# A change to a kernel

A Trainium2 kernel in Tile. Each change is traced through the code before it is run; then its result is given, and at the end why.

## The inputs

From the reference program:

~~~python
kernel_name = 'mk_conv_preact_d4_conv_nchw128_3db239'
~~~

The reference program's inputs, by name, type and shape:

~~~text
x: float32 [4, 128, 128, 128]
L0_conv_offset_w: float32 [27, 128, 3, 3]
L0_conv_offset_b: float32 [27]
L0_conv_weight: float32 [128, 128, 3, 3]
L1_conv_w3: float32 [16, 128, 5, 7]
L1_conv_w4: float32 [16, 16]
L1_conv_w5: float32 [128, 16]
L2_conv_pre_w: float32 [128]
L2_conv_pre_b: float32 [128]
L2_conv_post_w: float32 [128]
L2_conv_post_b: float32 [128]
L2_conv_dw_w: float32 [64, 1, 3, 3]
L2_conv_in_proj_w: float32 [256, 64]
L2_conv_conv_w: float32 [128, 1, 3, 3]
L2_conv_conv_b: float32 [128]
L2_conv_x_proj_w: float32 [4, 36, 128]
L2_conv_dt_w: float32 [4, 128, 4]
L2_conv_dt_b: float32 [4, 128]
L2_conv_A_logs: float32 [512, 16]
L2_conv_Ds: float32 [512]
L2_conv_out_norm_w: float32 [128]
L2_conv_out_norm_b: float32 [128]
L2_conv_out_proj_w: float32 [64, 128]
L3_conv_W: float32 [128, 128, 3, 3]
L3_conv_b: float32 [128]
~~~

## The kernel

This version passes the check below. Parts that the changes do not touch are left out, as marked.

~~~python
from contextlib import ExitStack
import numpy as np
import concourse.bass as bass
import concourse.tile as tile
from concourse import mybir
from concourse.masks import make_identity
from concourse._compat import with_exitstack
F32 = mybir.dt.float32
I32 = mybir.dt.int32
U32 = mybir.dt.uint32
AF = mybir.ActivationFunctionType
ALU = mybir.AluOpType
PSUM = bass.MemoryType.PSUM
DRAM = bass.MemoryType.DRAM
P = 128
H = 128
W = 128
HW = H * W
R = 4
N = R * W
NBLK = H // R
KK = 9
NST = 16
NDIR = 4
DTR = 4
HALF = P // 2
Q = 32
NG = 4
# ... lines 29 to 34 left out
ROWS = 16
BPS = ROWS // R
SB = 8
BPB = SB // R
# ... lines 39 to 49 left out
def row_span(y0, shift, top, rows=R):
    lo, hi = max(0, -(y0 + shift)), min(rows, H - (y0 + shift))
    if lo >= hi:
        return None
    return slice(lo, hi), slice(y0 + lo + shift - top, y0 + hi + shift - top)
def keep_order(tc, started):
    last = {}
    for ins in tc.nc.cur_bb.bb.instructions[started:]:
        before = last.get(ins.engine)
        if before is not None:
            tc.add_manual_dep(
                ins,
                before,
# ... lines 63 to 66 left out
def staged(n, steps):
    for t in range(n + max(lag for lag, _ in steps)):
        for lag, what in steps:
            if 0 <= t - lag < n:
                what(t - lag)
                yield (t + 1) / (n + max(lag for lag, _ in steps))
@with_exitstack
def conv_preact_kernel(ctx: ExitStack, tc: tile.TileContext, a: dict, nb: int):
    nc = tc.nc
    x_in, out = a["x"], a["out"]
    const = ctx.enter_context(tc.tile_pool(name="const", bufs=1))
    small = ctx.enter_context(tc.tile_pool(name="small", bufs=2))
    dram = ctx.enter_context(tc.tile_pool(name="dram", bufs=2, space=DRAM))
    hp = ctx.enter_context(tc.tile_pool(name="sch", bufs=4))
    bp = ctx.enter_context(tc.tile_pool(name="scb", bufs=2))
    sp = ctx.enter_context(tc.tile_pool(name="scp", bufs=2))
    pss = ctx.enter_context(tc.tile_pool(name="scps", bufs=1, space=PSUM))
    psb = ctx.enter_context(tc.tile_pool(name="bgps", bufs=1, space=PSUM))
    def load(pool, src, shape, name, **kw):
        t = pool.tile(shape, F32, name=name, **kw)
        nc.sync.dma_start(t, src)
# ... lines 88 to 93 stand in the diff
    nc.scalar.preload_act_table_set(LOG_EXP)
# ... lines 95 to 100 stand in the diff
    def col(i):
        return vec[:, i : i + 1]
    def eps_col(value, name):
        t = const.tile([P, 1], F32, name=name)
        nc.vector.memset(t, value)
        return t
    gn_eps = eps_col(GN_EPS, "gn_eps")
    pre_eps = eps_col(PRE_EPS, "pre_eps")
    out_eps = eps_col(OUT_EPS, "out_eps")
    minus = eps_col(-1.0, "minus")
    zero = const.tile([P, 2 * P], F32, name="zero")
    nc.vector.memset(zero, 0.0)
    xdt = load(const, a["xdt"], [DTR, NDIR, P], "xdt_sb")
    dtt = load(const, a["dtt"], [DTR, NDIR, P], "dtt_sb")
    wd = const.tile([P, NDIR, P], F32, name="wd")
    for k in range(NDIR):
# ... lines 117 to 119 left out
    neg_a = load(const, a["alog"], [P, NDIR, NST], "neg_a")
    nc.scalar.activation(neg_a, neg_a, AF.Exp)
    nc.vector.tensor_scalar_mul(neg_a, neg_a, -1.0)
    ds = const.tile([P, 1], F32, name="ds")
    nc.vector.reduce_sum(ds, vec[:, V_DS : V_DS + NDIR], axis=mybir.AxisListType.X)
    def blk(t, i):
        return t[:, i * N : (i + 1) * N]
    def rows_of(t, y, n):
        return t[:, y * W : (y + n) * W].rearrange("p (r w) -> p r w", w=W)
    def flat(t):
        return t.rearrange("p r w -> p (r w)")
    def rsqrt(dst, src, eps):
        nc.scalar.activation(dst, src, AF.Ln, bias=eps)
        nc.scalar.activation(dst, dst, AF.Exp, scale=-0.5)
    def gn_affine(stats):
# ... lines 135 to 141 left out
        nc.vector.scalar_tensor_tensor(e, d, d, mv[:, 1:2], ALU.mult, ALU.add)
# ... lines 143 to 147 left out
        nc.vector.scalar_tensor_tensor(sh, pm, -1.0, sc, ALU.mult, ALU.mult)
# ... lines 149 to 151 left out
    def image(name, parts=P):
        return dram.tile([parts, HW], F32, name=name)
    def layer0_table(st):
        xb = x_in[st["b"]].rearrange("c h w -> c (h w)")
        stats = new_stats(st["b"], 0)
        table = dram.tile([TW * TW, 4 * P], F32, name="table")
        tv = table.rearrange("(y x) (q c) -> y x q c", x=TW, q=4)
        xnd = image("xnd")
        with ExitStack() as s:
            lp = s.enter_context(tc.tile_pool(name="l0l", bufs=2))
            got = {}
            def fetch(j):
                got[j] = load(lp, xb[:, 2 * j * N : 2 * (j + 1) * N], [P, 2 * N], "xst", bufs=3)
            def measure(j):
                for i in range(2):
                    nc.vector.bn_stats(stats[:, 2 * j + i, :], blk(got[j], i))
            for f in staged(NBLK // 2, [(0, fetch), (2, measure)]):
                yield 0.25 * f
            sc, sh = gn_affine(stats)
            for y, q in ((0, 0), (H, 2)):
                dst = tv[y, :, q : q + 2, :].rearrange("x q c -> x (q c)")
                nc.sync.dma_start(dst[0:W], zero[0:W])
                nc.sync.dma_start(dst[W : W + 1], zero[0:1])
            for x, q, y in ((0, 0, 1), (W, 1, 1), (0, 2, 0), (W, 3, 0)):
                nc.sync.dma_start(tv[y : y + H, x, q, :], zero[:, 0:P])
            yield 0.25
            def fetch_block(i):
                got["x", i] = load(lp, blk(xb, i), [P, N], "xt", bufs=4)
# ... lines 180 to 186 stand in the diff
                    nc.tensor.transpose(
                        pt[:, r * P : (r + 1) * P], got["n", i][:, r * W : (r + 1) * W], ident
                    )
            def put(i):
                y = i * R
                gt = lp.tile([P, R, P], F32, name="gt")
# ... lines 193 to 203 stand in the diff
        table, xnd = st["table"], st["xn"]
        keep, stats_out = image("x1d"), new_stats(st["b"], 1)
        with ExitStack() as s:
            wp = s.enter_context(tc.tile_pool(name="l0w", bufs=1))
            ow = load(wp, a["ow"], [P, KK, Q], "ow_sb")
            ob = load(wp, a["ob"].partition_broadcast(P), [P, Q], "ob_sb")
            w0 = load(wp, a["w0"], [P, KK, P], "w0_sb")
            xbase = load(wp, a["xbase"], [P, KK], "xbase_sb")
            gp = s.enter_context(tc.tile_pool(name="l0g", bufs=5))
            pp = s.enter_context(tc.tile_pool(name="l0p", bufs=2))
            mp = s.enter_context(tc.tile_pool(name="l0m", bufs=1))
            def floor_weights(pos, tag):
                shape = [P, ROWS * KK]
                whole = mp.tile(shape, I32, name=f"whole{tag}")
                nc.vector.tensor_copy(whole, pos)
                low = mp.tile(shape, F32, name=f"low{tag}")
# ... lines 220 to 234 left out
            def fetch_strip(j):
                y0 = j * ROWS
                top, end = max(0, y0 - 1), min(H, y0 + ROWS + 1)
                xs = pp.tile([P, ROWS + 2, W], F32, name="xs", bufs=1)
                nc.sync.dma_start(xs[:, 0 : end - top, :], rows_of(xnd, top, end - top))
                ybase = pp.tile([P, ROWS, KK], F32, name="ybase")
                nc.sync.dma_start(ybase, a["ybase"][y0 : y0 + ROWS].partition_broadcast(P))
                got["s", j] = xs, ybase, top
            def positions(j):
                y0 = j * ROWS
# ... lines 245 to 248 left out
                for t, ty, tx in taps():
                    for q in range(BPS):
                        rs = row_span(y0 + q * R, ty, top)
                        if rs is not None:
                            (ro, rf), (co, cf) = rs, span(tx, W)
                            jobs[q].append((po3[q * Q : (q + 1) * Q, ro, co], ow[:, t, :], xs[:, rf, cf]))
                for n in range(KK):
                    for q in range(BPS):
                        if n < len(jobs[q]):
                            dst, wt, src = jobs[q][n]
                            nc.tensor.matmul(dst, wt, src, start=n == 0, stop=n == len(jobs[q]) - 1)
# ... lines 260 to 267 left out
                off = mp.tile([P, ROWS, Q], F32, name="off")
                nc.vector.tensor_tensor(
                    off,
                    pt.rearrange("p (n c) -> p n c", c=Q),
                    ob.unsqueeze(1).to_broadcast([P, ROWS, Q]),
# ... lines 273 to 275 left out
                nc.scalar.activation(mask, off[:, :, 18:27], AF.Exp, scale=-1.0)
                yield
                got_axis = []
                for axis in range(2):
                    pos = mp.tile([P, ROWS, KK], F32, name=f"pos{axis}")
                    nc.vector.tensor_scalar(
                        pos, off[:, :, axis:18:2], -MAX_OFF, MAX_OFF, ALU.max, ALU.min
                    )
                    base = ybase if axis == 0 else xbase.unsqueeze(1).to_broadcast([P, ROWS, KK])
                    nc.vector.tensor_tensor(pos, pos, base, ALU.add)
                    got_axis.append((yield from floor_weights(pos.rearrange("p r k -> p (r k)"), axis)))
# ... lines 287 to 294 left out
                nc.vector.scalar_tensor_tensor(hy, hy, float(TW), hx, ALU.mult, ALU.add)
# ... lines 296 to 305 left out
            def gather(n):
                i, k, j, q = where(n)
                if k == 0:
                    got["x", i] = load(pp, blk(xb, i), [P, N], "xres", bufs=3)
                idx = got["i", j][1]
                got["g", n] = g = gp.tile([P, R, 4, P], F32, name="g")
                for r in range(R):
                    m = (r * BPS + q) * KK + k
                    nc.gpsimd.indirect_dma_start(
# ... lines 315 to 317 left out
                        in_offset=bass.IndirectOffsetOnAxis(ap=idx[:, m : m + 1], axis=0),
                    )
            def weigh_low(n):
                i, k, j, q = where(n)
                wv, g = got["i", j][0], got["g", n]
                for r in range(R):
                    for c in range(3):
                        nc.scalar.activation(
                            g[:, r, c, :], g[:, r, c, :], AF.Copy, scale=wv[:, r, q, k, c : c + 1]
                        )
            def weigh(n):
                i, k, j, q = where(n)
                wv, g = got["i", j][0], got.pop(("g", n))
                nc.vector.tensor_tensor(
                    g[:, :, 3, :], g[:, :, 3, :],
                    wv[:, :, q, k, 3:4].to_broadcast([P, R, P]), ALU.mult,
# ... lines 334 to 337 left out
            def turn(n):
                v = got.pop(("v", n))
                got["t", n] = pst = bank(1 + n % 2, "pst")
                for r in range(R):
                    nc.tensor.transpose(pst[:, r * P : (r + 1) * P], v[:, r, :], ident)
            def copy(n):
                got["c", n] = smp = pp.tile([P, N], F32, name="smp")
                nc.scalar.copy(smp, got.pop(("t", n)))
            def project(n):
                i, k, j, q = where(n)
                if k == 0:
                    got["a", i] = bank(0, "acc")
                nc.tensor.matmul(got["a", i], w0[:, k, :], got.pop(("c", n)), start=k == 0, stop=k == KK - 1)
            def add(n):
                i, k, j, q = where(n)
                if k < KK - 1:
                    return
# ... lines 355 to 361 stand in the diff
            yield from ((0.0 for _ in positions(0)))
            steps = [(6, add), (5, copy), (0, gather), (2, weigh_low), (4, turn), (3, weigh), (5, project)]
            for t in range(total + 6):
                f = t / (total + 6)
                if t % per == per - BPS * 2 and t // per + 1 < H // ROWS:
                    fetch_strip(t // per + 1)
                for lag, what in steps:
                    if what is gather and t % per == per - BPS and t // per + 1 < H // ROWS:
                        yield from (f for _ in positions(t // per + 1))
# ... lines 371 to 376 stand in the diff
        x1d, stats = st["x1"], st["stats1"]
        keep, stats_out = image("x2d"), new_stats(st["b"], 2)
        with ExitStack() as s:
            wp = s.enter_context(tc.tile_pool(name="l1w", bufs=1))
            pp = s.enter_context(tc.tile_pool(name="l1p", bufs=2))
            w3 = load(wp, a["w3"], [P, 5, M], "w3_sb")
            w4 = load(wp, a["w4"], [16, M], "w4_sb")
            w5 = load(wp, a["w5"], [16, P], "w5_sb")
            pw = bank(0, "pw")
            nc.tensor.matmul(pw[0:M, 0:P], w4, w5, start=True, stop=True)
            w54 = wp.tile([M, P], F32, name="w54")
            nc.scalar.copy(w54, pw[0:M, 0:P])
            moved = []
            for n in range(2):
                t = wp.tile([M, SB, W], F32, name=f"moved{n}")
                nc.gpsimd.memset(t, 0.0)
                moved.append(t)
            sc, sh = gn_affine(stats)
            got = {}
            def strip(i):
                y0 = i // BPB * SB
                return max(0, y0 - 4), min(H, y0 + SB + 4)
            def fetch(i):
                if i % BPB == 0:
                    top, end = strip(i)
                    got["x", i // BPB] = xr = pp.tile([P, SB + 8, W], F32, name="xr")
                    nc.sync.dma_start(xr[:, 0 : end - top, :], rows_of(x1d, top, end - top))
            def normalise(i):
                j = i // BPB
                top, end = strip(i)
                if i % BPB == 0:
                    got["n", j] = pp.tile([P, SB + 8, W], F32, name="xn1", bufs=3)
                half = (end - top + 1) // 2
                o = slice(0, half) if i % BPB == 0 else slice(half, end - top)
                for y in range(o.start, o.stop, R):
                    sl = slice(y, min(y + R, o.stop))
                    nc.scalar.activation(
                        got["n", j][:, sl, :], got["x", j][:, sl, :], AF.Identity, bias=sh, scale=sc
                    )
            def rows_in(i):
                xn, top = got["n", i // BPB], strip(i)[0]
# ... lines 418 to 420 left out
                for n, (ky, (o, f)) in enumerate(use):
                    nc.tensor.matmul(
                        p1[:, o, :], w3[:, ky, :], xn[:, f, :], start=n == 0, stop=n == len(use) - 1
                    )
            def copy(i):
                j, q = divmod(i, BPB)
                if q == 0:
                    got["t", j] = pp.tile([M, SB, W], F32, name="t")
                nc.scalar.copy(got["t", j][:, q * R : (q + 1) * R, :], got.pop(("p", i)))
            def move(i):
                j, q = divmod(i, BPB)
                if q == BPB - 1:
                    for kx in range(7):
                        o, f = span(3 * kx - 9, W)
                        part = slice(kx * 16, (kx + 1) * 16)
                        nc.sync.dma_start(moved[j % 2][part, :, o], got["t", j][part, :, f])
            def fetch_block(i):
                got["r", i] = load(pp, blk(x1d, i), [P, N], "xr1", bufs=4)
            def columns_in(i):
                j, q = divmod(i, BPB)
                got["q", i] = p2 = bank(1, "p2")
                nc.tensor.matmul(
                    p2, w54, flat(moved[j % 2][:, q * R : (q + 1) * R, :]), start=True, stop=True
                )
            def add(i):
# ... lines 446 to 455 stand in the diff
        x2d, stats = st["x2"], st["stats2"]
        zd, yd = image("zd"), image("yd", HALF)
        urow, ucol = image("urow"), image("ucol")
        low = slice(0, HALF)
        with ExitStack() as s:
            wp = s.enter_context(tc.tile_pool(name="l2w", bufs=1))
            pp = s.enter_context(tc.tile_pool(name="l2p", bufs=2))
            inx = load(wp, a["inx"], [P, P], "inx_sb")
            inz = load(wp, a["inz"], [P, P], "inz_sb")
            convw = load(wp, a["convw"].partition_broadcast(P), [P, KK, P], "convw_sb")
            dww = load(wp, a["dww"], [P, KK], "dww_sb")
            yield 0.0
            diag = wp.tile([P, KK, HALF], F32, name="diag")
            for t in range(KK):
                nc.vector.tensor_mul(convw[:, t, :], convw[:, t, :], inx)
                nc.vector.tensor_scalar_mul(diag[:, t, :], ident[:, 0:HALF], dww[:, t : t + 1])
# ... lines 472 to 481 left out
            def fetch(i):
                if i < NBLK:
                    got["x", i] = load(pp, blk(x2d, i), [P, N], "xr2", bufs=4)
            def centre(i):
                got["d", i] = pd = bank(2, "pd2")
                nc.tensor.matmul(pd, cms, got.pop(("x", i)), start=True, stop=True)
            def square(i):
                pd = got.pop(("d", i))
# ... lines 490 to 496 left out
            def invert(i):
                rsqrt(got["s", i], got.pop(("v", i)), pre_eps)
            def scale(i):
                d = got["d", i]
                nc.gpsimd.tensor_mul(d, d, got.pop(("s", i)))
# ... lines 502 to 505 left out
            def affine(i):
                d = got.pop(("d", i)).rearrange("p (r w) -> p r w", w=W)
                jobs = [(i, slice(1, R + 1), slice(0, R))]
                if i > 0:
                    jobs.append((i - 1, slice(R + 1, R + 2), slice(0, 1)))
                if i + 1 < NBLK:
                    jobs.append((i + 1, slice(0, 1), slice(R - 1, R)))
                for m, to, of in jobs:
                    nc.scalar.activation(
                        window(m)[:, to, :], d[:, of, :], AF.Identity, bias=col(V_PREB), scale=col(V_PREW)
# ... lines 516 to 521 left out
                py3 = py[low].rearrange("p (r w) -> p r w", w=W)
                use = [(t, row_span(i * R, ty, i * R - 1), span(tx, W)) for t, ty, tx in taps()]
                use = [v for v in use if v[1] is not None]
                for n, (t, (ro, rf), (co, cf)) in enumerate(use):
                    first, final = n == 0, n == len(use) - 1
                    nc.tensor.matmul(px3[:, ro, co], convw[:, t, :], win[:, rf, cf], start=first, stop=final)
                    nc.tensor.matmul(py3[:, ro, co], diag[:, t, :], win[:, rf, cf], start=first, stop=final)
                    if n % 2:
                        yield
            def copy(i):
                j, q = divmod(i, BPB)
                if q == 0:
                    got["us", j] = pp.tile([P, SB, W], F32, name="u2")
                    got["zs", j] = pp.tile([P, SB, W], F32, name="z2")
                sl = slice(q * R, (q + 1) * R)
                nc.scalar.activation(
                    flat(got["us", j][:, sl, :]), got.pop(("u", i)), AF.Identity, bias=col(V_CONVB)
# ... lines 539 to 545 stand in the diff
            def finish_strip(i):
                j, q = divmod(i, BPB)
                z = got["zs", j]
                nc.scalar.copy(flat(z[:, q * R : (q + 1) * R, :]), got.pop(("z", i)))
                if q < BPB - 1:
                    return
                u = got.pop(("us", j))
                del got["zs", j]
                y0 = j * SB
                yield
# ... lines 556 to 563 stand in the diff
                o = y0 % CH
# ... lines 565 to 571 stand in the diff
            order = [(0, fetch), (2, centre), (3, spread_variance), pause, pause, (2, square), (3, invert),
                     (4, scale), (7, convolve), (5, affine), pause, (7, copy), (7, gate), pause, pause,
                     (7, finish_strip)]
            for t in range(NBLK + 7):
                f = (t + 1) / (NBLK + 7)
                for step in order:
                    if step is not None:
                        lag, what = step
                        if not 0 <= t - lag < NBLK:
                            continue
                        more = what(t - lag)
# ... lines 583 to 588 stand in the diff
        ys = (image("yrow"), image("ycol"))
        seq = []
        for n, k in enumerate((0, 2, 1, 3)):
            back = k >= 2
            order = reversed(range(NBLK)) if back else range(NBLK)
            seq += [(k, i, back, n % 2 == 1) for i in order]
        carries = {}
        blocks = [{} for _ in seq] + [None]
        def fetch(t):
            if t < len(seq):
                k, i, _, _ = seq[t]
                blocks[t]["u"] = load(sp, blk(us[k % 2], i), [P, N], "u", bufs=3)
        def prepare(t):
            k, i, back, second = seq[t]
            c = blocks[t]
            if k not in carries:
                carries[k] = small.tile([P, NST], F32, name="carry")
                nc.vector.memset(carries[k], 0.0)
            u = c["u"]
            pdt = pss.tile([P, N], F32, name="pdt", tag="misc")
            nc.tensor.matmul(pdt, wd[:, k, :], u, start=True, stop=True)
            yield
# ... lines 611 to 618 stand in the diff
            px = pss.tile([P, N], F32, name="pxbc", tag="misc")
            nc.tensor.matmul(px, xbc[:, k, :], u, start=True, stop=True)
            yield
            one_e = sp.tile([P, N], F32, name="one_e", bufs=1)
            nc.scalar.activation(one_e, e, AF.Identity, bias=1.0)
            yield
            ln = sp.tile([P, N], F32, name="ln", bufs=1)
            nc.scalar.activation(ln, one_e, AF.Ln)
            yield
            nc.scalar.activation(one_e, one_e, AF.Identity, bias=minus)
            yield
            bc = sp.tile([2 * NST, N], F32, name="bc")
# ... lines 631 to 663 stand in the diff
            k, i, back, second = seq[t]
            if g == 0 and half == 0:
                c["y"] = pss.tile([P, N], F32, name="yacc")
            for ng in (2 * half, 2 * half + 1):
                last = g == NG - 1 and ng == NG - 1
                nc.tensor.matmul(
                    c["y"], gather[:, g, :], c["h", g][:, ng, :],
                    start=g == 0 and ng == 0, stop=last and not second,
                )
            if last and second:
                nc.tensor.matmul(c["y"], ident, c["before"], start=False, stop=True)
        def finish(t):
# ... lines 676 to 682 stand in the diff
            h, cb = blocks[t]["h", g], blocks[t]["cb"]
            end = 0 if back else N - 1
            sl = slice(2 * half, 2 * half + 2)
            n = g * NG + 2 * half
            nc.scalar.copy(carries[k][:, n : n + 2].unsqueeze(2), h[:, sl, end : end + 1])
            nc.gpsimd.tensor_mul(h[:, sl, :], h[:, sl, :], cb[:, sl, :])
        for t in range(3):
            fetch(t)
# ... lines 691 to 700 stand in the diff
            c = blocks[t]
            carry = carries[k]
            more = prepare(t + 2) if t + 2 < len(seq) else iter(())
            fetch(t + 3)
            for g in range(NG):
                then = (t, g + 1) if g + 1 < NG else (t + 1, 0)
                soon = (t, g + 2) if g + 2 < NG else (t + 1, g + 2 - NG)
# ... lines 708 to 719 stand in the diff
                        finish(t - 1)
                    if t + 1 < len(seq):
                        spread_states(t + 1, "bb")
                    if second:
                        c["before"] = load(sp, blk(ys[k % 2], i), [P, N], "before")
                if g == 2 and t + 1 < len(seq):
                    spread_states(t + 1, "cb")
# ... lines 727 to 732 stand in the diff
                        decay(t, g, 3)
                        if before[0] >= 0:
                            sums(*before, 0)
                    if ng == 3:
                        if before[0] >= 0:
                            sums(*before, 1)
                    o, f = h[:, ng, :], c["a", n]
                    if back:
                        o, f = o[:, ::-1], f[:, ::-1]
                    nc.vector.tensor_tensor_scan(o, f, o, carry[:, n : n + 1], ALU.mult, ALU.add)
                    if ng == 3 and then[0] < len(seq):
                        decay(*then, 0)
                    next(more, None)
                    yield (t * NST + n + 1) / slots
            for _ in more:
                pass
        t = len(seq) - 1
        outputs(t, NG - 1, 1)
# ... lines 751 to 756 stand in the diff
        keep, stats_out = image("x3d"), new_stats(st["b"], 3)
        yrow, ycol = st["y"]
        urow = st["u"][0]
        with ExitStack() as s:
            wp = s.enter_context(tc.tile_pool(name="l2tw", bufs=1))
            lp = s.enter_context(tc.tile_pool(name="l2tl", bufs=3))
            pp = s.enter_context(tc.tile_pool(name="l2tp", bufs=2))
            outt = load(wp, a["outt"], [P, P], "outt_sb")
            event = load(wp, a["event"], [P, HALF], "event_sb")
            cmd = wp.tile([P, P], F32, name="cmd")
            nc.vector.tensor_scalar_mul(cmd, cmat, ds)
            po = bank(0, "po0")
            nc.tensor.matmul(po[:, 0:P], outt, cmat, start=True, stop=True)
            ow_w = wp.tile([P, P], F32, name="ow_w")
            nc.vector.tensor_scalar_mul(ow_w, po[:, 0:P], col(V_ONW))
            ow_b = wp.tile([P, P], F32, name="ow_b")
# ... lines 773 to 778 left out
            def fetch(i):
# ... lines 780 to 785 left out
                got["in", i] = (
                    got["c"],
                    load(lp, blk(yrow, i), [P, N], "yrl"),
                    load(lp, blk(urow, i), [P, N], "url"),
                )
            def fetch_gate(i):
                got["z", i] = load(lp, blk(st["z"], i), [P, N], "zl", bufs=5)
                got["y", i] = load(lp, blk(st["y1"], i), [HALF, N], "yl", bufs=5)
            def fetch_skip(i):
                got["x", i] = load(lp, blk(st["x2"], i), [P, N], "xl", bufs=4)
            def centre(i):
                cols, yr, ur = got.pop(("in", i))
# ... lines 798 to 805 left out
            def square(i):
                p = got.pop(("p", i))
# ... lines 808 to 814 left out
            def invert(i):
                rsqrt(got["s", i], got.pop(("v", i)), out_eps)
            def gated(i):
                d = got["d", i]
                nc.gpsimd.tensor_mul(d, d, got.pop(("s", i)))
                nc.gpsimd.tensor_mul(d, d, got["z", i])
            def project(i):
                got["q", i] = pj = bank(2, "pj3")
                nc.tensor.matmul(pj, ow_w, got.pop(("d", i)), start=True, stop=False)
                nc.tensor.matmul(pj, ow_b, got.pop(("z", i)), start=False, stop=False)
                nc.tensor.matmul(pj, evc, got.pop(("y", i)), start=False, stop=True)
            def square_out(i):
                p = got.pop(("q", i))
# ... lines 828 to 830 left out
                nc.scalar.activation(sq, p, AF.Square)
            def spread_out(i):
                got["w", i] = pv = bank(1, "pv4")
                nc.tensor.matmul(pv, jmat, got["t", i], start=True, stop=True)
            def invert_out(i):
                rsqrt(got["t", i], got.pop(("w", i)), pre_eps)
            def scale(i):
                d = got["e", i]
                nc.gpsimd.tensor_mul(d, d, got.pop(("t", i)))
            def affine(i):
                d = got["e", i]
                nc.scalar.activation(d, d, AF.Identity, bias=col(V_POSTB), scale=col(V_POSTW))
            def add(i):
                d = got.pop(("e", i))
                nc.gpsimd.tensor_add(d, d, got.pop(("x", i)))
                got["o", i] = d
# ... lines 847 to 853 stand in the diff
                     (5, project), (6, spread_out), pause, (8, add), pause, (5, square_out),
                     (6, invert_out), (7, scale)]
            for t in range(NBLK + 9):
                for step in order:
                    if step is not None:
                        lag, what = step
                        if not 0 <= t - lag < NBLK:
# ... lines 861 to 866 stand in the diff
        ob = out[st["b"]].rearrange("c h w -> c (h w)")
        with ExitStack() as s:
            wp = s.enter_context(tc.tile_pool(name="l3w", bufs=1))
            pp = s.enter_context(tc.tile_pool(name="l3p", bufs=2))
            w = load(wp, a["w_l3"], [P, KK, P], "w_l3_sb")
            for t in (1, 3, 5, 7):
                nc.vector.tensor_scalar_add(w[:, t, :], w[:, t, :], -THETA)
            nc.vector.tensor_scalar_add(w[:, 4, :], w[:, 4, :], 4.0 * THETA)
            edge = wp.tile([P, P], F32, name="edge")
            nc.vector.memset(edge, -THETA)
            sc, sh = gn_affine(stats)
            got = {}
            def strip(i):
                y0 = i // BPB * SB
                return max(0, y0 - 1), min(H, y0 + SB + 1)
            def fetch(i):
                if i % BPB == 0:
                    top, end = strip(i)
                    got["x", i // BPB] = xr = pp.tile([P, SB + 2, W], F32, name="xr3", bufs=4)
                    nc.sync.dma_start(xr[:, 0 : end - top, :], rows_of(x3d, top, end - top))
            def normalise(i):
                j = i // BPB
                top, end = strip(i)
                if i % BPB == 0:
                    got["n", j] = pp.tile([P, SB + 2, W], F32, name="xn3", bufs=3)
                half = (end - top + 1) // 2
                o = slice(0, half) if i % BPB == 0 else slice(half, end - top)
                nc.scalar.activation(
                    got["n", j][:, o, :], got["x", j][:, o, :], AF.Identity, bias=sh, scale=sc
                )
            def convolve(i):
                y, top = i * R, strip(i)[0]
                xn = got["n", i // BPB]
                got["p", i] = p = bank(i % 3, "p3").rearrange("p (r w) -> p r w", w=W)
                jobs = []
                for t, ty, tx in taps():
                    rs = row_span(y, ty, top)
                    if rs is not None:
                        (ro, rf), (co, cf) = rs, span(tx, W)
                        jobs.append((p[:, ro, co], w[:, t, :], xn[:, rf, cf]))
                at = slice(y - top, y - top + R)
                for x in (0, W - 1):
                    jobs.append((p[:, :, x : x + 1], edge, xn[:, at, x : x + 1]))
                for r, edge_row in ((0, 0), (R - 1, H - 1)):
                    if y + r == edge_row:
                        jobs.append((p[:, r, :], edge, xn[:, y - top + r, :]))
                for n, (dst, wt, src) in enumerate(jobs):
                    nc.tensor.matmul(dst, wt, src, start=n == 0, stop=n == len(jobs) - 1)
                    if n % 3 == 2:
                        yield
            def add(i):
                y, top = i * R, strip(i)[0]
                o = pp.tile([P, N], F32, name="o")
                at = slice(y - top, y - top + R)
# ... lines 921 to 927 stand in the diff
                    fetch(t)
                if 0 <= t - 2 < NBLK:
                    normalise(t - 2)
                    yield f
                if 0 <= t - 5 < NBLK:
                    add(t - 5)
                    yield f
# ... lines 935 to 940 stand in the diff
        for stage, st, w in parts:
            for f in stage(st):
                yield (done + w * f) / total
# ... lines 944 to 955 stand in the diff
    tail = [(layer2_post, 15), (layer3, 19)]
    drain(chain([(f, sts[0], w) for f, w in head]))
    for b in range(nb):
        side = []
        if b > 0:
            side += [(f, sts[b - 1], w) for f, w in tail]
        if b + 1 < nb:
            side += [(f, sts[b + 1], w) for f, w in head]
        together(scan(sts[b]), chain(side) if side else iter(()))
    drain(chain([(f, sts[nb - 1], w) for f, w in tail]))
    keep_order(tc, started)
def layouts(i):
    def c(v):
        return np.ascontiguousarray(v)
    def taps_first(w):
        o, ci, kh, kw = w.shape
        return c(w.transpose(1, 2, 3, 0).reshape(ci, kh * kw, o))
    def rows(v, top, shape):
        z = np.zeros(shape, v.dtype)
        z[top : top + v.shape[0]] = v
        return z
    f = np.float32
    ka = np.arange(KK)
    eye = np.eye(P, dtype=f)
    x = {"x": c(i["x"])}
    ow = np.zeros((P, KK, Q), f)
    ow[:, :, 0:27] = taps_first(i["L0_conv_offset_w"])
    x["ow"] = ow
    x["ob"] = rows(i["L0_conv_offset_b"], 0, (Q,))
    x["w0"] = taps_first(i["L0_conv_weight"])
    x["w3"] = c(i["L1_conv_w3"].transpose(1, 2, 3, 0).reshape(P, 5, 7 * 16))
    x["w4"] = c(np.tile(i["L1_conv_w4"], (1, 7)))
    x["w5"] = c(i["L1_conv_w5"].T)
    x["inx"] = rows(i["L2_conv_in_proj_w"][:P].T, HALF, (P, P))
    x["inz"] = rows(i["L2_conv_in_proj_w"][P:].T, HALF, (P, P))
    x["convw"] = c(i["L2_conv_conv_w"].reshape(P, KK).T)
    x["dww"] = rows(i["L2_conv_dw_w"].reshape(HALF, KK), 0, (P, KK))
    xp = i["L2_conv_x_proj_w"]
    x["xdt"] = c(xp[:, :DTR].transpose(1, 0, 2))
# ... lines 995 to 1002 stand in the diff
    x["w_l3"] = taps_first(i["L3_conv_W"])
    v = [i[n] for n in ("L2_conv_pre_w", "L2_conv_pre_b", "L2_conv_post_w", "L2_conv_post_b", "L2_conv_conv_b",
                        "L2_conv_out_norm_w", "L2_conv_out_norm_b", "L3_conv_b")]
    x["vec"] = c(np.stack(v + list(i["L2_conv_dt_b"]) + list(i["L2_conv_Ds"].reshape(NDIR, P)), axis=1))
    x["gmat"] = np.kron(np.eye(P // 4, dtype=f), np.full((4, 4), 0.25, f))
    x["jmat"] = np.full((P, P), 1.0 / P, f)
# ... lines 1009 to 1015 stand in the diff
    x["xbase"] = (np.arange(W)[:, None] - 1 + ka % 3).astype(f)
    return x
def kernel(**inputs):
    import concourse.bacc as _bacc
    import concourse.tile as _tile
    from concourse import mybir as _mybir
    from concourse.bass_utils import run_bass_kernel_spmd as _run
    arrays = layouts({k: np.asarray(v) for k, v in inputs.items()})
    nc = _bacc.Bacc("TRN2", target_bir_lowering=False, num_devices=1)
    args, feed = {}, {}
    for name, v in arrays.items():
        feed[f"in_{name}_dram"] = v
        args[name] = nc.dram_tensor(f"in_{name}_dram", v.shape, _mybir.dt.from_np(v.dtype), kind="ExternalInput").ap()
    args["out"] = nc.dram_tensor("out_0_dram", arrays["x"].shape, F32, kind="ExternalOutput").ap()
    with _tile.TileContext(nc) as tc:
        conv_preact_kernel(tc, args, arrays["x"].shape[0])
    r = _run(nc, [feed], core_ids=[0])
    return r.results[0]["out_0_dram"]
~~~

## The check

Each version is built for the chip and then run in the instruction-level simulator with its race detector on. The run must end, and the outputs must be finite and agree with the reference within bounds. A version can fail by a data race, a semaphore race, a deadlock, NaN or inf, wrong values, a read of memory that it has not written, or a refusal by the build. The simulator fills memory that was never written with NaN and refuses most reads of bytes that still belong to an earlier tile. Tile gives a tile its slot at its first write; tiles of one tag take their slots in the order in which the code first writes them, while other ready work may be reordered; a deadlock over slots is found when the kernel is built.

## Change 1, to the kernel above

~~~diff
--- before.py
+++ after.py
@@ -88,6 +88,17 @@
         return t
     def bank(which, name):
         return psb.tile([P, N], F32, name=name, tag=f"bank{which}")
+    waiting = []
+    def store(dst, src, after=3):
+        waiting.append([after, dst, src])
+    def tick():
+        for w in waiting:
+            w[0] -= 1
+        while waiting and waiting[0][0] <= 0:
+            nc.sync.dma_start(*waiting.pop(0)[1:])
+    def flush():
+        while waiting:
+            nc.sync.dma_start(*waiting.pop(0)[1:])
     ident = const.tile([P, P], F32, name="ident")
     make_identity(nc, ident)
     started = len(tc.nc.cur_bb.bb.instructions)
@@ -95,6 +106,7 @@
     gmat = load(const, a["gmat"], [P, P], "gmat_sb")
     jmat = load(const, a["jmat"], [P, P], "jmat_sb")
     cmat = load(const, a["cmat"], [P, P], "cmat_sb")
+    spread = load(const, a["spread"], [P, NG, P], "spread_sb")
     gather = load(const, a["gather"], [P, NG, P], "gather_sb")
     xbc = load(const, a["xbc"], [P, NDIR, P], "xbc_sb")
     vec = load(const, a["vec"], [P, NVEC], "vec_sb")
@@ -180,7 +192,7 @@
             def normalise(i):
                 got["n", i] = xn = lp.tile([P, N], F32, name="xn", bufs=3)
                 nc.scalar.activation(xn, got["x", i], AF.Identity, bias=sh, scale=sc)
-                nc.sync.dma_start(blk(xnd, i), xn)
+                store(blk(xnd, i), xn)
             def turn(i):
                 got["t", i] = pt = bank(i % 2, "pt")
                 for r in range(R):
@@ -193,11 +205,12 @@
                 nc.scalar.copy(gt, got["t", i])
                 for q in range(4):
                     ty, tx = y + 1 - q // 2, 1 - q % 2
-                    nc.sync.dma_start(
+                    store(
                         tv[ty : ty + R, tx : tx + W, q, :].rearrange("y x c -> x y c"), gt
                     )
             for f in staged(NBLK, [(4, put), (0, fetch_block), (2, normalise), (3, turn)]):
                 yield 0.25 + 0.75 * f
+            flush()
         st["table"], st["xn"] = table, xnd
     def layer0(st):
         xb = x_in[st["b"]].rearrange("c h w -> c (h w)")
@@ -355,7 +368,7 @@
                 x1 = pp.tile([P, N], F32, name="x1")
                 nc.vector.tensor_add(x1, got.pop(("a", i)), got.pop(("x", i)))
                 nc.vector.bn_stats(stats_out[:, i, :], x1)
-                nc.sync.dma_start(blk(keep, i), x1)
+                store(blk(keep, i), x1)
             total = NBLK * KK
             per = BPS * KK
             fetch_strip(0)
@@ -371,6 +384,7 @@
                     if 0 <= t - lag < total:
                         what(t - lag)
                         yield f
+            flush()
         st["x1"], st["stats1"] = keep, stats_out
     def layer1(st):
         M = 7 * 16
@@ -446,10 +460,11 @@
                 x2 = pp.tile([P, N], F32, name="x2")
                 nc.vector.tensor_add(x2, got.pop(("q", i)), got.pop(("r", i)))
                 nc.vector.bn_stats(stats_out[:, i, :], x2)
-                nc.sync.dma_start(blk(keep, i), x2)
+                store(blk(keep, i), x2)
             steps = [(0, fetch), (9, add), (5, copy), (2, normalise), (4, rows_in), (5, move),
                      (6, fetch_block), (8, columns_in)]
             yield from staged(NBLK, steps)
+            flush()
         st["x2"], st["stats2"] = keep, stats_out
     def layer2_pre(st):
         CH = 32
@@ -539,7 +554,7 @@
                 )
                 yt = pp.tile([HALF, N], F32, name="yt")
                 nc.scalar.copy(yt, got.pop(("y", i))[low])
-                nc.sync.dma_start(blk(yd, i), yt)
+                store(blk(yd, i), yt)
             def gate(i):
                 got["z", i] = pz = bank(2, "pz")
                 nc.tensor.matmul(pz, inz, flat(got.pop(("w", i))[:, 1 : R + 1, :]), start=True, stop=True)
@@ -556,8 +571,8 @@
                 nc.scalar.activation(u, u, AF.Silu)
                 nc.scalar.activation(z, z, AF.Silu)
                 nc.scalar.preload_act_table_set(LOG_EXP)
-                nc.sync.dma_start(rows_of(urow, y0, SB), u)
-                nc.sync.dma_start(rows_of(zd, y0, SB), z)
+                store(rows_of(urow, y0, SB), u)
+                store(rows_of(zd, y0, SB), z)
                 yield
                 if y0 % CH == 0:
                     got["c"] = pp.tile([P, W, CH], F32, name="cols", bufs=1)
@@ -565,7 +580,7 @@
                 nc.scalar.copy(got["c"][:, :, o : o + SB].rearrange("p w h -> p h w"), u)
                 if (y0 + SB) % CH == 0:
                     c0 = y0 + SB - CH
-                    nc.sync.dma_start(
+                    store(
                         ucol.rearrange("p (w h) -> p w h", h=H)[:, :, c0 : c0 + CH], got["c"]
                     )
             pause = None
@@ -583,6 +598,7 @@
                         if more is not None:
                             yield from (f for _ in more)
                     yield f
+            flush()
         st["z"], st["y1"], st["u"] = zd, yd, (urow, ucol)
     def scan(st):
         us = st["u"]
@@ -611,8 +627,7 @@
             dtb = col(V_DTB + k)
             e = sp.tile([P, N], F32, name="e", bufs=1)
             nc.scalar.activation(e, pdt, AF.Abs, bias=dtb)
-            steps = sp.tile([P, 2, N], F32, name="steps")
-            delta, du = steps[:, 0, :], steps[:, 1, :]
+            delta = sp.tile([P, N], F32, name="delta")
             nc.scalar.activation(delta, pdt, AF.Relu, bias=dtb)
             yield
             nc.scalar.activation(e, e, AF.Exp, scale=-1.0)
@@ -631,33 +646,34 @@
             nc.scalar.copy(bc, px[0 : 2 * NST])
             nc.gpsimd.tensor_sub(e, e, one_e)
             c["bc"] = bcd = dram.tile([2, NST, N], F32, name="bcd", bufs=4)
-            nc.sync.dma_start(bcd.rearrange("j s t -> (j s) t"), bc)
+            store(bcd.rearrange("j s t -> (j s) t"), bc)
             yield
             nc.gpsimd.tensor_add(ln, ln, e)
             yield
             nc.gpsimd.tensor_add(delta, delta, ln)
+            c["steps"] = sd = dram.tile([P, N], F32, name="stepsd", bufs=4)
+            store(sd, delta)
             yield
-            yield
-            nc.vector.tensor_mul(du, delta, u)
-            yield
-            c["steps"] = sd = dram.tile([P, 2, N], F32, name="stepsd", bufs=4)
-            nc.sync.dma_start(sd, steps)
-        def spread_step(t, g):
-            p = sp.tile([P, 2, N], F32, name="spread", bufs=3)
-            src = blocks[t]["steps"][g * Q : (g + 1) * Q].rearrange("c j t -> c (j t)")
-            nc.sync.dma_start(p, src.unsqueeze(0).to_broadcast([P // Q, Q, 2 * N]))
-            blocks[t]["p", g] = p
+            c["du"] = du = sp.tile([P, N], F32, name="du", bufs=3)
+            nc.gpsimd.tensor_mul(du, delta, u)
+        def spread_inputs(t, g):
+            blocks[t]["pdu", g] = p = pss.tile([P, N], F32, name="dub")
+            nc.tensor.matmul(p, spread[:, g, :], blocks[t]["du"], start=True, stop=True)
+        def spread_steps(t, g):
+            blocks[t]["p", g] = p = sp.tile([P, N], F32, name="spread", bufs=4)
+            src = blocks[t]["steps"][g * Q : (g + 1) * Q]
+            nc.sync.dma_start(p, src.unsqueeze(1).to_broadcast([Q, P // Q, N]))
         def spread_states(t, what):
-            p = bp.tile([P, NG, N], F32, name=what)
-            src = blocks[t]["bc"][("bb", "cb").index(what)].rearrange("(n s) t -> n s t", n=NG)
-            for n in range(NG):
-                nc.sync.dma_start(p[:, n, :], src[n].unsqueeze(1).to_broadcast([P // Q, Q, N]))
-            blocks[t][what] = p
+            blocks[t][what] = p = bp.tile([P, NG, N], F32, name=what)
+            src = blocks[t]["bc"][("bb", "cb").index(what)].rearrange("(s n) t -> s (n t)", n=NG)
+            nc.sync.dma_start(
+                p.rearrange("p n t -> p (n t)"), src.unsqueeze(0).to_broadcast([Q, P // Q, NG * N])
+            )
         def decay(t, g, ng):
             k = seq[t][0]
             n = g * NG + ng
-            pa = pss.tile([P, N], F32, name="pa", bufs=3)
-            nc.scalar.activation(pa, blocks[t]["p", g][:, 0, :], AF.Exp, scale=neg_a[:, k, n : n + 1])
+            pa = pss.tile([P, N], F32, name="pa", bufs=2)
+            nc.scalar.activation(pa, blocks[t]["p", g], AF.Exp, scale=neg_a[:, k, n : n + 1])
             blocks[t]["a", n] = pa
         def sums(t, g, half):
             c = blocks[t]
@@ -676,7 +692,7 @@
             k, i, back, second = seq[t]
             y = sp.tile([P, N], F32, name="y")
             nc.scalar.copy(y, blocks[t]["y"])
-            nc.sync.dma_start(blk(ys[k % 2], i), y)
+            store(blk(ys[k % 2], i), y)
             blocks[t] = None
         def outputs(t, g, half):
             k, i, back, second = seq[t]
@@ -691,10 +707,12 @@
         for t in range(2):
             for _ in prepare(t):
                 pass
+        flush()
         for what in ("bb", "cb"):
             spread_states(0, what)
         for g in range(2):
-            spread_step(0, g)
+            spread_steps(0, g)
+        spread_inputs(0, 0)
         decay(0, 0, 0)
         slots = len(seq) * NST
         for t, (k, i, back, second) in enumerate(seq):
@@ -708,12 +726,12 @@
                 before = (t, g - 1) if g else (t - 1, NG - 1)
                 c["h", g] = h = hp.tile([P, NG, N], F32, name="h", bufs=3)
                 nc.vector.tensor_tensor(
-                    h, c["p", g][:, 1, :].unsqueeze(1).to_broadcast([P, NG, N]), c["bb"], ALU.mult
+                    h, c["pdu", g].unsqueeze(1).to_broadcast([P, NG, N]), c["bb"], ALU.mult
                 )
                 if before[0] >= 0:
                     outputs(*before, 1)
                 if soon[0] < len(seq):
-                    spread_step(*soon)
+                    spread_steps(*soon)
                 decay(t, g, 1)
                 if g == 1:
                     if t > 0:
@@ -727,6 +745,8 @@
                 for ng in range(NG):
                     n = g * NG + ng
                     if ng == 1:
+                        if then[0] < len(seq):
+                            spread_inputs(*then)
                         decay(t, g, 2)
                     if ng == 2:
                         outputs(t, g, 0)
@@ -751,6 +771,7 @@
         sums(t, 3, 0)
         sums(t, 3, 1)
         finish(t)
+        flush()
         st["y"] = ys
     def layer2_post(st):
         CH = 16
@@ -847,7 +868,7 @@
             def measure(i):
                 d = got.pop(("o", i))
                 nc.vector.bn_stats(stats_out[:, i, :], d)
-                nc.sync.dma_start(blk(keep, i), d)
+                store(blk(keep, i), d)
             pause = None
             order = [(0, fetch), (1, fetch_gate), (5, fetch_skip), (2, centre), (3, spread_variance), pause,
                      (9, measure), (8, affine), pause, (2, square), (3, invert), (4, gated),
@@ -861,6 +882,7 @@
                             continue
                         what(t - lag)
                     yield (t + 1) / (NBLK + 9)
+            flush()
         st["x3"], st["stats3"] = keep, stats_out
     def layer3(st):
         x3d, stats = st["x3"], st["stats3"]
@@ -921,7 +943,7 @@
                 nc.vector.scalar_tensor_tensor(
                     o, flat(got.pop(("p", i))), col(V_B3), flat(got["x", i // BPB][:, at, :]), ALU.add, ALU.add
                 )
-                nc.sync.dma_start(blk(ob, i), o)
+                store(blk(ob, i), o)
             for t in range(NBLK + 6):
                 f = (t + 1) / (NBLK + 6)
                 if t < NBLK:
@@ -935,6 +957,7 @@
                 if 0 <= t - 4 < NBLK:
                     yield from (f for _ in convolve(t - 4))
                     yield f
+            flush()
     def chain(parts):
         total = sum(w for _, _, w in parts)
         done = 0.0
@@ -944,12 +967,13 @@
             done += w
     def drain(gen):
         for _ in gen:
-            pass
+            tick()
     def together(main, side):
         at = 0.0
         for f in main:
             while at < f:
                 at = next(side, 1.0)
+            tick()
         drain(side)
     sts = [{"b": b} for b in range(nb)]
     head = [(layer0_table, 8), (layer0, 46), (layer1, 12), (layer2_pre, 36)]
@@ -995,8 +1019,8 @@
     x["dtt"] = c(i["L2_conv_dt_w"].transpose(2, 0, 1))
     x["xbc"] = np.zeros((P, NDIR, P), f)
     x["xbc"][:, :, 0 : 2 * NST] = xp[:, DTR:].transpose(2, 0, 1)
-    al = i["L2_conv_A_logs"].reshape(NDIR, NG, Q, NG, NST // NG)
-    x["alog"] = c(al.transpose(4, 2, 0, 1, 3).reshape(P, NDIR, NST))
+    al = i["L2_conv_A_logs"].reshape(NDIR, NG, Q, P // Q, NG)
+    x["alog"] = c(al.transpose(2, 3, 0, 1, 4).reshape(P, NDIR, NST))
     ow = np.zeros((P, P), f)
     ow[:, 1::2] = i["L2_conv_out_proj_w"].T
     x["outt"] = c(ow.T)
@@ -1009,7 +1033,8 @@
     x["cmat"] = eye - x["jmat"]
     x["gather"] = np.zeros((P, NG, P), f)
     for g in range(NG):
-        x["gather"][:, g, g * Q : (g + 1) * Q] = np.tile(np.eye(Q, dtype=f), (P // Q, 1))
+        x["gather"][:, g, g * Q : (g + 1) * Q] = np.repeat(np.eye(Q, dtype=f), P // Q, axis=0)
+    x["spread"] = c(x["gather"].transpose(2, 1, 0))
     x["event"] = c((np.repeat(np.eye(HALF, dtype=f), 2, axis=1) * (np.arange(P) % 2 == 0).astype(f)).T)
     x["ybase"] = (np.arange(H)[:, None] - 1 + ka // 3).astype(f)
     x["ybase"] = c(x["ybase"].reshape(H // ROWS, BPS, R, KK).transpose(0, 2, 1, 3).reshape(H, KK))
~~~

### Trace

1. The diff in order:
   - `waiting`, `store(after=3)`, `tick`, `flush`: stores become queue entries, issued later on `nc.sync`.
   - New constant `spread_sb`, [P, NG, P].
   - `layer0_table`: stores of `xn` (bufs 3) and `gt` (bufs 2) go through `store`, with a `flush` at the end.
   - `layer0`, `layer1`: `x1` and `x2` deferred, with a flush each.
   - `layer2_pre`: `yt`, `u`, `z` and `cols` deferred, with a flush.
   - `scan.prepare`: `steps` becomes `delta`. `bc` and `delta` are stored deferred, and `du` (bufs 3) is made on GpSimd.
   - `spread_step` splits into `spread_inputs` (PSUM `dub`) and `spread_steps` (SBUF `spread`, bufs 4). `spread_states` uses one DMA, and `pa` drops from 3 bufs to 2.
   - `finish`: the `y` store to `ys` is deferred. There are flushes after the prologue and at the end.
   - `layer2_post` and `layer3`: deferred, with a flush each. `drain` and `together` call `tick`.
   - `alog`, `gather`, `spread`: new host layouts.

2. PSUM. Before: `misc` 1, `yacc` 1, `pa` 3, `bank0..2` 3, which is 8 banks. After: `misc` 1, `yacc` 1, `dub` 1, `pa` 2, `psb` 3, again 8. The vector multiply reads `c["pdu", g]` from PSUM and `c["bb"]` from SBUF, so it has one PSUM input, which is what the Trainium skill's PSUM page allows. GpSimd's `tensor_mul(du, delta, u)` touches SBUF only. Closed.

3. SBUF in the scan. Before: `steps` 2 x 4 KiB and `spread` 3 x 4 KiB, 20 KiB in all. After: `delta` 2 x 2, `spread` 4 x 2, `du` 3 x 2, and the constant 2, again 20 KiB. There is no growth.

4. Layout. `spread_steps` puts channel c on partitions 4c..4c+3 (`unsqueeze(1)` to [Q, 4, N]). `spread_states` with `(s n) t -> s (n t)`, broadcast on a leading Q, puts state 4s+n on partition 4c+s at column block n. `alog` reshapes to (dir, g, c, s, n) and transposes (2, 3, 0, 1, 4), giving row 4c+s and column g*4+n. `np.repeat(eye(Q), 4, axis=0)` sends row 4c+s to channel c. `spread` is its transpose, of shape [channel, g, partition], so the matmul gives du of channel g*32+c on partition 4c+s. All four agree.

5. `dub` has one slot. `spread_inputs(*then)` is issued at ng == 1, after the multiply into `h` read the previous `pdu`. The next multiply opens the next g. `du` of block t+1 was made by `prepare(t + 1)` during block t-1. With bufs 3, blocks t, t+1 and t+2 fit. `pa` with two slots: `decay(t, g, 2)` at ng == 1 follows the scan of ng == 0. Closed.

6. The deferral raises one question for every DRAM tile: is the store issued in program order before the load? Dependencies come from the traced order, so a load traced before its store sees only older bytes. `prepare(t + 2)` stores `bcd` and `stepsd` during block t. Their first readers, `spread_steps(t+2, 0)` at g == 2 and `spread_states(t+2, "bb")` at g == 1, are in block t+1. At least 16 ticks pass per block, so three ticks are enough. Prologue: `flush()` stands before `spread_states(0, ...)`. Closed.

7. Stage hand-over: `xnd`, `table`, `x1d`, `x2d`, `zd`, `yd`, `urow`, `ucol` and `x3d` are read only in a later stage, and each stage ends with `flush()`. Closed for all of these.

8. `ys` inside `scan`. `seq` is built from k = 0, 2, 1, 3 with `second` set for k = 2 and k = 3:
   - t = 0: k = 0, i = 0, not second.
   - t = 31: k = 0, i = 31, not second.
   - t = 32: k = 2, i = 31 (reversed), second.
   - t = 33: k = 2, i = 30.
   
   At t = 32, g == 1, the code runs `finish(t - 1)`, that is `finish(31)`. Its last action is now `store(blk(ys[k % 2], i), y)` on `ys[0]` block 31, with counter 3. In the same g == 1 block come `spread_states(t + 1, "bb")` and then `c["before"] = load(sp, blk(ys[k % 2], i), [P, N], "before")`, with k % 2 = 0 and i = 31. That is the same block of the same image.

9. Can a tick or flush fall between the two? `tick` is called in `drain` and `together` only after a yield of the generator. Between `finish(t - 1)` and the `before` load there is no yield, and `load` calls `nc.sync.dma_start` at once. `flush` is called at stage ends and after the prologue, not here. The counter is still 3 when the load is traced. The old code issued the store directly in `finish`, so the load followed it and was ordered by the dependency. Now the load comes first, and the store is traced three yields later, ordered behind it only as a write after read.

10. What the load receives. `ys = (image("yrow"), image("ycol"))` is freshly allocated for the scan. In the first batch nothing else writes block 31 of `yrow`: `finish(0..30)` covers blocks 0 to 30. The bytes are the simulator's NaN fill. In the code `c["before"]` is then an operand of `nc.tensor.matmul(c["y"], ident, c["before"], start=False, stop=True)`. `finish(32)` copies the sum `c["y"]` to `y` and stores it over block 31 of `yrow`, which `layer2_post` reads. At t = 33, i = 30, written by `finish(30)` in block 31, is well past its ticks, so the other blocks are fine. The same case returns at t = 96 (k = 3, i = 31 after k = 1, i = 31) for `ycol`.

11. Slot pressure from the late stores. Layer 0 stores `x1` every 9 steps and `x2` has several ticks per step, so two slots suffice. `cols` (bufs 1) is rewritten four strips later. In the last `drain`, `layer2_post` yields once per step, so `store(blk(keep, i), d)` is issued after step i+11 while `square_out(i+4)` allocates at step i+9. Whether that cycles depends on the bufs of the tile made in lines 828 to 830, which are left out. With 5 slots, the fetches of the following step need only work traced before `square_out`, and no cycle forms. With 4 it could form through `pj3` and `zl`. The printed lines do not decide this.

12. Weighing. The `before` load at t = 32 precedes its store on every schedule, since the traced order itself is wrong. It is not a race, because Tile orders the pair, only in the reversed sense. It is not a merely stale finite value in the first batch, because the image was never written there. The forecast is a NaN arising from the load of unwritten DRAM. The nearest alternative label is the unwritten read itself, and a slot deadlock in the last `layer2_post` remains possible but unproven.

Verdict before the run: it produces NaN or inf (chance of passing: 4 in 100).

### Result

The version produced NaN or inf.

~~~text
NonfiniteError: yrow_14786 has 65536 nan elements, 100%
~~~

## Trying a fix

Steps 8 to 10 found this fault: the 65536 NaN elements of `yrow_14786` are one 128 x 512 block, number 31, loaded at t = 32 before its deferred store. The load must follow that store; taking it at `g == 2` keeps deferral and also mends `ycol` at t = 96.

~~~diff
--- before.py
+++ after.py
@@ -739,6 +739,6 @@
                     if t + 1 < len(seq):
                         spread_states(t + 1, "bb")
-                    if second:
-                        c["before"] = load(sp, blk(ys[k % 2], i), [P, N], "before")
+                if g == 2 and second:
+                    c["before"] = load(sp, blk(ys[k % 2], i), [P, N], "before")
                 if g == 2 and t + 1 < len(seq):
                     spread_states(t + 1, "cb")
~~~

`finish(31)` queues its store with counter 3 at g == 1; the four yields of that group tick it, so the third issues it before g == 2 traces the load. The sum that uses `before` comes only after the last scans of the block, in `sums(t, 3, 1)`. No tile is added. The remaining risk is a second fault behind the NaN, such as a race or wrong value from another deferred store; the printed order shows none. Chance of passing: 90 in 100.

The patched version passed the check.

The pass confirms the cause: with the load one group later, its block is stored first. The patched version was not run on a chip. The patch cures the fault and keeps every store deferred; it gives up one group of lead between the load of `before` and its use in `sums(t, 3, 1)`. A direct `nc.sync.dma_start` in `finish` would also mend it, at the price of that one deferral.

## Why change 1 failed

Tile orders a load and a store of the same bytes by their traced order: a load traced first is never made to wait for the store, which is only kept behind it. Before the change, the direct `dma_start` in `finish` put the store first. A chip would be harmed too (not run): the emitted order makes the DMA read old DRAM bytes.

The trace in hindsight. The forecast was right; steps 8 and 9 decided it. Step 8's "Its last action is now `store(...)`" is false: `blocks[t] = None` follows it, without effect on the finding. Step 11's "`cols` (bufs 1) is rewritten four strips later" is false as an account of the late store: the store comes in the fourth strip of a group (`(y0 + SB) % CH == 0`), and the rewrite comes in the very next strip (`y0 % CH == 0`). Step 11 is also false where it says that `layer2_post` "yields once per step" and that the store "is issued after step i+11": the `yield` stands inside `for step in order`, so each entry that runs and each pause gives a tick. In the last `drain` the store of block i is therefore issued in step i+9 itself, before `square_out(i+4)`. The slot doubt rested on that miscount as well as on left-out lines. The patched version keeps those deferred stores and builds, so no such deadlock exists in it.

To carry over. When direct DRAM stores become queued ones, find each later load of the same bytes that no flush separates from the queueing, and count the ticks between queueing and load; with fewer than the counter, the load is traced before its store.
